# A change to a kernel

A Trainium2 kernel in raw Bass. Each change is traced through the code before it is run; then its result is given, and at the end why.

## The inputs

From the reference program:

~~~python
kernel_name = 'mk_conv_seq_d4_conv_nchw128_r2_a26876'
~~~

The reference program's inputs, by name, type and shape:

~~~text
x: float32 [4, 64, 32, 32]
L0_conv_w1: float32 [64, 64]
L0_conv_b1: float32 [64]
L0_conv_w2: float32 [64, 64]
L0_conv_b2: float32 [64]
L0_conv_w3: float32 [64, 64]
L0_conv_b3: float32 [64]
L0_conv_wd1: float32 [64, 64]
L0_conv_bd1: float32 [64]
L0_conv_wd2: float32 [64, 64]
L0_conv_bd2: float32 [64]
L0_conv_alpha: float32 []
L1_conv_w1: float32 [64, 64, 3, 3]
L1_conv_alpha1: float32 [1]
L1_conv_gamma1: float32 [64]
L1_conv_beta1: float32 [64]
L1_conv_w2: float32 [64, 64, 3, 3]
L1_conv_alpha2: float32 [1]
L1_conv_gamma2: float32 [64]
L1_conv_beta2: float32 [64]
L2_conv_w1: float32 [64, 64, 3, 3]
L2_conv_w2: float32 [64, 64, 3, 3]
L2_conv_gamma1: float32 [64]
L2_conv_beta1: float32 [64]
L2_conv_mean1: float32 [64]
L2_conv_var1: float32 [64]
L2_conv_gamma2: float32 [64]
L2_conv_beta2: float32 [64]
L2_conv_mean2: float32 [64]
L2_conv_var2: float32 [64]
L3_conv_w1: float32 [16, 64]
L3_conv_g1: float32 [16]
L3_conv_b1: float32 [16]
L3_conv_x_min: float32 [16, 4]
L3_conv_x_max: float32 [16, 4]
L3_conv_y_min: float32 [16, 4]
L3_conv_y_max: float32 [16, 4]
L3_conv_g2: float32 [64]
L3_conv_b2: float32 [64]
~~~

## The kernel

This version passes the check below. Parts that the changes do not touch are left out, as marked.

~~~python
from contextlib import ExitStack
import concourse.bass as bass
from concourse import mybir
F32 = mybir.dt.float32
BF16 = mybir.dt.bfloat16
F32R = mybir.dt.float32r
ALU = mybir.AluOpType
ACT = mybir.ActivationFunctionType
AX = mybir.AxisListType
NB, C, H, W = 4, 64, 32, 32
S2 = W // 2
HW = H * W
HALF = H * S2
JT = HW // 128
PITCH = S2 + 1
PAD = 1 + (H + 2) * PITCH + 1
OC, BOX = 16, 4
EPS = 1e-5
MAGIC = 12582912.0
QN, QP = -4.0, 3.0
LEVELS = 15.0
PIECES = 8
LSQ_G = float((C * C * 9 * QP) ** -0.5)
(P_B1, P_B2, P_B3, P_BD1, P_BD2, P_ALPHA, P_LA, P_L1G, P_L1B, P_L2G, P_L2B, P_L2M, P_L2V, P_G1, P_BT1,
 P_G2, P_BT2, P_XMAX, P_XMIN, P_YMAX, P_YMIN, P_W1) = (
    0, 1, 2, 3, 4, 5, 6, 8, 10, 12, 14, 16, 18, 20, 21, 22, 38, 54, 118, 182, 246, 310)
P_COLS = 326
K_ID, K_AVG2, K_AVG8, K_AVGQ, K_IR, K_IR1, K_JW, K_JW1, K_MASK = 0, 128, 256, 384, 512, 544, 576, 608, 640
K_COLS = 644
HEAD = 6
WA_COLS = 640 + HEAD
NA, NBW = 384, 192
WARM = 7
RELU_DVE = (0, 8)
D_AFTER = 3
H_BANK, HT_BANK, AVG_BANK = 6, 4, 5
BANKS = ((6, 4, 5, 0), (7, 1, 2, 3))
def c_after(b):
    return 5
def b_after(b):
    return 1 if b == 0 else 0
def attention_uses():
    uses = [("C", 0), ("B", 0)]
    for b in range(NB):
        for t in range(JT):
            uses.append(("S", b * JT + t))
            if b == 0 and t == 1:
                uses.append(("D", 0))
            if b + 1 < NB and t in (b_after(b), c_after(b), D_AFTER):
                uses.append(({b_after(b): "B", c_after(b): "C", D_AFTER: "D"}[t], b + 1))
    return uses
def build(nc, x, wa, wconv, par, cst, out):
    uses = attention_uses()
    by_act, by_dve = [], []
# ... lines 55 to 59 left out
    with ExitStack() as ctx:
        def sb(name, shape, dt=F32):
            return ctx.enter_context(nc.sbuf_tensor(name, [128] + shape, dt))
        def sem(name):
            return ctx.enter_context(nc.semaphore(name))
        def sems(name, n):
            return [sem(f"{name}{i}") for i in range(n)]
        parm = sb("parm", [P_COLS])
        consts = sb("consts", [K_COLS])
# ... lines 69 to 99 left out
        hmv = sb("hmv", [2])
        h_dev, h_v, h_ve_t, h_recip, h_rstd, h_gain, h_mg = (sb(n, [1]) for n in (
            "h_dev", "h_v", "h_ve_t", "h_recip", "h_rstd", "h_gain", "h_mg"))
        h_a = sb("h_a", [1])
        h_b = sb("h_b", [1])
        st2 = sb("st2", [OC, 6])
        f_mean, f_v, f_recip, f_rstd, f_mg, f_mgr = (sb(n, [OC]) for n in (
            "f_mean", "f_v", "f_recip", "f_rstd", "f_mg", "f_mgr"))
        f_dev = sb("f_dev", [OC, 2])
        f_sq = sb("f_sq", [OC, 2])
        f_a = sb("f_a", [OC])
        f_b = sb("f_b", [OC])
        att = ExitStack()
        def sa(name, shape, dt=F32):
            return att.enter_context(nc.sbuf_tensor(name, [128] + shape, dt))
# ... lines 115 to 138 left out
        hs = sb("hs", [HALF])
        hblk = sb("hblk", [OC, 128])
        edge_buf = [rows_w[:].rearrange("q o n -> q (o n)")] + [box_t[:, i, :] for i in range(3)]
        xf, fo, ts = (box_t[:, i, :].rearrange("q (o n) -> q o n", o=OC) for i in range(3))
        ps = ctx.enter_context(nc.psum_tensor("ps", [128, 8, 512], F32))
        def slot(u):
            n = slot_of[u]
            return ps[:, 2 * n:2 * n + 2, :].rearrange("q a n -> q (a n)")
        y_of = (y1, y2, y3)
        def image(part, b, kh=1, ds=0, q=slice(0, 128)):
            first = 1 + PITCH * kh + ds
            return img[q, part, b, first:first + H * PITCH].rearrange("q (r s) -> q r s", s=PITCH)[:, :, 0:S2]
        def head(p):
            return wbc[:, 256 + p:257 + p]
        def as_rows(t):
            return t.rearrange("q (r s) -> q r s", s=S2)
        x_in = sems("x_in", NB)
        par_in, wa_in, cst_in, wconv_in = (sem(n) for n in ("par_in", "wa_in", "cst_in", "wconv_in"))
# ... lines 157 to 166 left out
        wq_zero, borders_zero, hblk_zero = (sem(n) for n in ("wq_zero", "borders_zero", "hblk_zero"))
# ... lines 168 to 175 left out
        x15_ready, xi_ready = sem("x15_ready"), sem("xi_ready")
        h_raw, h_mv, h_avg, h_var, h_vavg, h_ve, h_sqrt, h_ab, h_ready = (sem(n) for n in (
            "h_raw", "h_mv", "h_avg", "h_var", "h_vavg", "h_ve", "h_sqrt", "h_ab", "h_ready"))
        tr_ready, hblk_act, hblk_dve = sem("tr_ready"), sem("hblk_act"), sem("hblk_dve")
        t_ready, ts_act, f_ready = sem("t_ready"), sem("ts_act"), sem("f_ready")
        xt_ready, xf_ready = sem("xt_ready"), sem("xf_ready")
        f_stat, f_avg, f_sqr, f_vavg, f_ve, f_sqrt, f_bias, f_scale, f_add, f_out = (sem(n) for n in (
            "f_stat", "f_avg", "f_sqr", "f_vavg", "f_ve", "f_sqrt", "f_bias", "f_scale", "f_add", "f_out"))
        chain = sem("dve_chain")
        pchain = sem("pool_chain")
        stored, f_out_dve = sem("stored"), sem("f_out_dve")
        warm = spin[:]
        block = ctx.enter_context(nc.Block())
        @block.sync
        def _(sp):
            sp.dma_start(xd[:, 0, :], x[:, 0:HALF]).then_inc(x_in[0], 16)
            sp.wait_ge(wa_in, 16)
            sp.dma_start(wdd[:], wa[:, 256 + HEAD:WA_COLS]).then_inc(wdd_in, 16)
            sp.dma_start(parm[:], par).then_inc(par_in, 16)
            sp.dma_start(xd[:, 1, :], x[:, HALF:2 * HALF]).then_inc(x_in[1], 16)
            sp.dma_start(consts[:], cst).then_inc(cst_in, 16)
            for b in range(2, NB):
                sp.dma_start(xd[:, b, :], x[:, b * HALF:(b + 1) * HALF]).then_inc(x_in[b], 16)
            sp.dma_start(wraw[:].rearrange("q k n -> q (k n)"), wconv).then_inc(wconv_in, 16)
            for g in range(4):
                by_dve_relu = sum(o < 4 * (g + 1) for o in RELU_DVE)
                sp.wait_ge(f_out, 4 * (g + 1) - by_dve_relu)
                sp.wait_ge(f_out_dve, by_dve_relu)
                sp.dma_start(out[:, 512 * g:512 * (g + 1)],
                             fo[:, 4 * g:4 * g + 4, :].rearrange("q o n -> q (o n)")).then_inc(stored, 16)
            sp.wait_ge(stored, 64)
        @block.tensor
        def _(pe):
            mm = nc.tensor.matmul
            pe.wait_ge(warm_zero, 1)
            def keep_warm(n):
                for _ in range(n):
                    mm(ps[:, 6, :], warm[:, 0:128], warm, start=True, stop=True)
            keep_warm(WARM)
            def wait_slot(n):
                if n >= 3:
                    if uses[n - 3][0] == "D":
                        pe.wait_ge(d_done, by_dve[n - 3])
                    else:
                        pe.wait_ge(act_step, by_act[n - 3])
                        if n == 4:
                            pe.wait_ge(b_first, 2)
            def project(n, kind, b):
# ... lines 224 to 226 left out
                if kind == "C":
                    if b >= 2:
                        pe.wait_ge(gen[0], b - 1)
                    for p in range(2):
# ... lines 231 to 233 left out
                        last = mm(o[across, 0:HALF], wbc[q, 128 + 64 * p:192 + 64 * p], xd[q, b, :],
                                  start=True, stop=True)
                    last.then_inc(bc_ready, 1)
                    return
                if kind == "D" and b == 0:
# ... lines 239 to 271 left out
            def values(g):
                b, t = divmod(g, JT)
                y = ps[:, 6 + b % 2, :]
                if g == 0:
                    mm(y, wds[:], xd[:, b, :], start=True, stop=False)
                pe.wait_ge(dz_ready, g + 1)
                for p in range(2):
                    last = mm(y[64 * p:64 * p + 64, :], dz[:, g % 4, :], probs[:, g % 3, 512 * p:512 * p + 512],
                              start=False, stop=t == JT - 1)
                last.then_inc(pv_done, 1)
# ... lines 282 to 294 left out
            def arrived(k, b, part):
                if k == 3:
                    pe.wait_ge(q_ready, b + 1)
                else:
                    pe.wait_ge((hi_done, lo_done)[part], NB * k + b + 1)
            def main_taps(k, b, part, begin=True):
                arrived(k, b, part)
                for kh in range(3):
                    mm(ps[:, BANKS[k % 2][b], :], wq[:, k, kh, :], image(part, b, kh),
                       start=begin and part == kh == 0, stop=False)
# ... lines 305 to 319 left out
            def swap_images():
                swaps[0] += 2
                pe.wait_ge(sides_done, swaps[0])
            def convolve(k, b, begin=True):
                main_taps(k, b, 0, begin)
                main_taps(k, b, 1, begin)
            def convolve_rest(k):
                side_taps(k, 0, 1)
                convolve(k, 2)
                swap_images()
                side_taps(k, 1, 0, stop=True)
                arrived(k, 3, 0)
                arrived(k, 3, 1)
                side_taps(k, 2, 3, begin=True)
                convolve(k, 3, begin=False)
                swap_images()
                side_taps(k, 3, 2, stop=True)
            def keep_busy(n, bank):
                for _ in range(n):
                    mm(ps[:, bank, :], ident_bf[:], spin[:], start=True, stop=True)
            def average(k):
                spare = BANKS[1 - k][3]
                keep_busy(4, spare)
                pe.wait_ge(bn_mv[k], 1)
                mm(ps[:, BANKS[1 - k][0], 0:2], consts[:, K_AVG2:K_AVG2 + 128], mv[:, k, :],
                   start=True, stop=True).then_inc(bn_avg[k], 1)
                keep_busy((9, 15)[k], spare)
# ... lines 347 to 375 left out
            def residual(b, s):
                col = xi[:, b, :].rearrange("q (r s) -> q r s", s=S2)[:, :, s]
                pick = ident_bf[:].rearrange("q (p o x) -> q p o x", p=2, x=BOX)
                for x_ in range(BOX):
                    last = mm(ps[32 * x_:32 * x_ + 32, BANKS[1][b], 32 * s:32 * s + 32], col, pick[:, :, :, x_],
                              start=True, stop=True)
                return last
            def bottleneck(b):
                pe.wait_ge(xi_ready, b + 1)
                for i in range(3):
                    last = mm(ps[32 * b:32 * b + 32, H_BANK, :], wp[:, i, :], xi[:, b, :], start=i == 0, stop=i == 2)
                return last
            def residuals(b, h):
                for s in range(8 * h, 8 * h + 8):
                    last = residual(b, s)
                last.then_inc(xt_ready, 1)
            bottleneck(0)
            main_taps(3, 2, 0)
# ... lines 394 to 405 left out
            pe.wait_ge(h_mv, 1)
            mm(ps[:, AVG_BANK, 0:2], consts[:, K_AVG8:K_AVG8 + 128], hmv[:], start=True, stop=True).then_inc(h_avg, 1)
            keep_busy(3, BANKS[0][3])
            pe.wait_ge(h_var, 1)
            mm(ps[:, HT_BANK, 0:1], consts[:, K_AVG8:K_AVG8 + 128], h_v[:], start=True, stop=True).then_inc(h_vavg, 1)
            residuals(2, 0)
            residuals(2, 1)
            keep_busy(3, BANKS[0][3])
            pe.wait_ge(h_ready, 1)
            for sq in range(4):
                cols = slice(128 * sq, 128 * sq + 128)
                last = mm(ps[:, HT_BANK, cols], hs[:, cols], consts[:, K_ID:K_ID + 128], start=True, stop=True)
            last.then_inc(tr_ready, 1)
            residuals(3, 0)
            residuals(3, 1)
            keep_busy(2, BANKS[0][3])
            pe.wait_ge(hblk_act, 2)
            pe.wait_ge(hblk_dve, 2)
            pe.wait_ge(rows_ready, PIECES)
            pe.wait_ge(cols_placed, NB)
            def box_rows(g):
                pe.wait_ge(xf_ready, g + 1)
                for o in range(4 * g, 4 * g + 4):
                    last = mm(ps[:, BANKS[1][g], 128 * (o % 4):128 * (o % 4) + 128], hblk[:, o, :], rows_w[:, o, :],
                              start=True, stop=True)
                last.then_inc(t_ready, 1)
            def box_columns(g):
                pe.wait_ge(ts_act, g + 1)
                for o in range(4 * g, 4 * g + 4):
                    for x_ in range(BOX):
                        last = mm(ps[32 * x_:32 * x_ + 32, BANKS[0][g], 128 * (o % 4):128 * (o % 4) + 128],
                                  ts[:, o, 32 * x_:32 * x_ + 32],
                                  cols_blk[:, BOX * o + x_].rearrange("q b j -> q (b j)"), start=True, stop=True)
                last.then_inc(f_ready, 1)
            box_rows(0)
            box_rows(1)
            box_columns(0)
            box_rows(2)
            box_columns(1)
            box_rows(3)
            box_columns(2)
            box_columns(3)
            pe.wait_ge(f_stat, 1)
            avg, means, variances = consts[:, K_AVGQ:K_AVGQ + 128], ps[:, BANKS[1][0], 0:OC], ps[:, BANKS[1][1], 0:OC]
            mm(means, avg, st2[:, :, 1], start=True, stop=False)
            mm(means, avg, st2[:, :, 4], start=False, stop=True).then_inc(f_avg, 1)
            mm(variances, avg, st2[:, :, 2], start=True, stop=False)
            mm(variances, avg, st2[:, :, 5], start=False, stop=False)
            pe.wait_ge(f_sqr, 1)
            mm(variances, avg, f_sq[:, :, 0], start=False, stop=False)
            mm(variances, avg, f_sq[:, :, 1], start=False, stop=True).then_inc(f_vavg, 1)
        @block.scalar
        def _(act):
            act.dma_start(wbc[:], wa[:, 0:256 + HEAD]).then_inc(wa_in, 16)
            def run(o, i, f, **kw):
                return nc.scalar.activation(o, i, f, **kw)
            def b_out(b):
                act.wait_ge(bc_ready, 2 * b + 1)
                run(b32[:, b % 2, :], slot(("B", b)), ACT.Identity, bias=head(P_B1)).then_inc(act_step, 1)
            def c_out(b):
                act.wait_ge(bc_ready, 2 * b + 2)
                run(c32[:, b % 2, :], slot(("C", b))[:, 0:HALF], ACT.Identity, bias=nb2[:], scale=-1.0)\
                    .then_inc(act_step, 1)
            def exponentials(g):
                act.wait_ge(max_ready, g + 1)
                if g >= 3:
                    act.wait_ge(pv_done, g - 2)
                run(probs[:, g % 3, :], slot(("S", g)), ACT.Exp, bias=nmax[:, g:g + 1], scale=-1.0,
                    accum_out=zsum[:, g:g + 1]).then_inc(act_step, 1)
            def image_out(k, b, src, func, **kw):
                run(image(0, b), as_rows(src), func, **kw).then_inc(hi_done, 1)
                run(y_of[k][:, b, :], src, func, **kw).then_inc(gen[k], 1)
            def block0_out(b):
                act.wait_ge(pv_done, JT * (b + 1))
                image_out(0, b, ps[:, 6 + b % 2, :], ACT.Identity, bias=bd[:])
# ... lines 481 to 483 left out
            act.wait_ge(bc_ready, 1)
            run(c32[:, 0, :], slot(("C", 0))[:, 0:HALF], ACT.Identity, bias=nb2[:], scale=-1.0).then_inc(act_step, 1)
            act.wait_ge(bc_ready, 2)
            run(b32[:, 0, HALF:HW], slot(("B", 0))[:, HALF:HW], ACT.Identity, bias=head(P_B1))\
# ... lines 488 to 520 left out
            def inner(b):
                act.wait_ge(conv_done[2], b + 1)
                if b < 2:
                    act.wait_ge(gen[2], b + 3)
                else:
                    act.wait_ge(q_ready, b - 1)
                run(tmp[:, b % 2, :], ps[:, BANKS[0][b], :], ACT.Relu, bias=ev_bias[:, 0:1], scale=ev_scale[:, 0:1])\
                    .then_inc(q_relu, 1)
            def outer_out(b):
                act.wait_ge(sum_ready, b + 1)
                image_out(2, b, tmp[:, b % 2, :], ACT.Relu, bias=bn_b[:, 1:2])
            def scaled(b):
                act.wait_ge(gen[2], b + 1)
                run(x15[:, b, :], y3[:, b, :], ACT.Identity, bias=ev_bias[:, 1:2], scale=LEVELS)\
                    .then_inc(x15_ready, 1)
# ... lines 536 to 547 left out
            def x_out(b):
                act.wait_ge(xt_ready, 2 * (b + 1))
                run(xf[:, :, 32 * b:32 * b + 32], ps[:, BANKS[1][b], :].rearrange("q (j o) -> q o j", o=OC), ACT.Copy,
                    scale=1.0 / LEVELS).then_inc(xf_ready, 1)
            def rows_out(g):
                act.wait_ge(t_ready, g + 1)
                run(ts[:, 4 * g:4 * g + 4, :].rearrange("q o n -> q (o n)"), ps[:, BANKS[1][g], :], ACT.Copy)\
                    .then_inc(ts_act, 1)
            act.wait_ge(rows_ready, PIECES)
            x_out(0)
            x_out(1)
            act.wait_ge(h_ve, 1)
            run(h_rstd[:], h_recip[:], ACT.Sqrt).then_inc(h_sqrt, 1)
            act.wait_ge(h_ab, 2)
            run(hs[:].rearrange("q (s r) -> q r s", r=H), ps[:, H_BANK, :].rearrange("q (r s) -> q r s", s=S2),
                ACT.Relu, bias=h_b[:], scale=h_a[:]).then_inc(h_ready, 1)
            x_out(2)
            act.wait_ge(hblk_zero, 1)
            act.wait_ge(tr_ready, 1)
            for q in range(2):
                rows = slice(32 * q, 32 * q + 32)
                run(hblk[rows, :, rows], ps[rows, HT_BANK, :].rearrange("q (m o) -> q o m", o=OC), ACT.Copy)\
                    .then_inc(hblk_act, 1)
            x_out(3)
            for g in range(4):
                rows_out(g)
            act.wait_ge(f_ve, 1)
            run(f_rstd[:], f_recip[:], ACT.Sqrt).then_inc(f_sqrt, 1)
            act.wait_ge(f_bias, 1)
            for o in range(OC):
                if o not in RELU_DVE:
                    act.wait_ge(f_add, o + 1)
                    run(fo[:, o, :], fo[:, o, :], ACT.Relu, bias=f_b[:, o:o + 1]).then_inc(f_out, 1)
        @block.vector
        def _(dve):
            V = nc.vector
            links = [0]
            def link(ins):
                links[0] += 1
                ins.then_inc(chain, 1)
                dve.wait_ge(chain, links[0])
# ... lines 589 to 594 left out
            dve.wait_ge(wa_in, 16)
            V.tensor_scalar(nb2[:], head(P_B2), -1.0, None, ALU.mult).then_inc(biases, 1)
            V.tensor_tensor(bd[:], head(P_BD1), head(P_BD2), ALU.add).then_inc(biases, 1)
            V.tensor_copy(b3b[:], head(P_B3).to_broadcast([128, 128])).then_inc(w_sum, 1)
            def first_half_of_b():
                dve.wait_ge(bc_ready, 2)
                for cols in (slice(0, 128), slice(128, HALF)):
                    V.tensor_scalar(b32[:, 0, cols], slot(("B", 0))[:, cols], head(P_B1), None, ALU.add)\
                        .then_inc(b_first, 1)
            def value_weights():
                dve.wait_ge(w_fold, 1)
                alpha = head(P_ALPHA)
                V.tensor_scalar(wval[:], ps[:, 7, 0:64], alpha, None, ALU.mult).then_inc(w_val, 1)
                link(V.tensor_scalar(brow[:], ps[:, 7, 64:128], alpha, None, ALU.mult))
            def d_out(b):
                dve.wait_ge(d_ready, b + 1)
                if b >= 2:
                    dve.wait_ge(dz_ready, JT * (b - 1))
                both = slot(("D", b)).rearrange("q (p n) -> q p n", p=2)[:, :, 0:256]
                V.tensor_tensor(d32[:, b % 2].rearrange("q (p t) c -> q p t c", p=2),
                                both.rearrange("q p (t c) -> q p t c", c=C),
                                brow[:].unsqueeze(1).unsqueeze(1).to_broadcast([128, 2, JT // 2, C]), ALU.add)\
                    .then_inc(d_done, 1)
            def normalise(g):
                b, t = divmod(g, JT)
                dve.wait_ge(act_step, act_after[("S", g)])
                V.reciprocal(rz[:, g:g + 1], zsum[:, g:g + 1]).then_inc(rz_ready, 1)
                dve.wait_ge(rz_ready, g + 1)
                if t == 0:
                    dve.wait_ge(d_done, b + 1)
                if g >= 4:
                    dve.wait_ge(pv_done, g - 3)
                V.tensor_scalar(dz[:, g % 4, :], d32[:, b % 2, t, :], rz[:, g:g + 1], None, ALU.mult)\
                    .then_inc(dz_ready, 1)
            def low_part(k, b):
                dve.wait_ge(hi_done, NB * k + b + 1)
                dve.wait_ge(gen[k], b + 1)
                V.tensor_tensor(image(1, b), as_rows(y_of[k][:, b, :]), image(0, b).bitcast(F32), ALU.subtract)\
                    .then_inc(lo_done, 1)
            def place_b(k, src, nbw):
                for half in range(2):
                    q = slice(64 * half, 64 * half + 64)
                    o = slice(64 * (1 - half), 64 * (1 - half) + 64)
                    yield wq[q, k, 3:3 + nbw, o], src[q, NA:NA + 64 * nbw].rearrange("q (a n) -> q a n", n=64)
# ... lines 639 to 649 left out
            def lsq_clip(k):
                dve.wait_ge(wconv_in, 16)
                link(V.tensor_scalar(wtmp[:, k, :], wraw[:, k, :], lsq_r[:, k:k + 1], QP, ALU.mult, ALU.min))
            def lsq_round(k):
                w = wtmp[:, k, :]
                link(V.tensor_scalar(w, w, QN, MAGIC, ALU.max, ALU.add))
            def lsq_main(k):
                dve.wait_ge(wq_zero, 1)
                V.tensor_scalar(wq[:, k, 0:3, :], wtmp[:, k, 0:NA].rearrange("q (a n) -> q a n", n=128), MAGIC, None,
                                ALU.subtract).then_inc(wq_ready[k], 3)
            def lsq_side(k):
                for o, i in place_b(k, wtmp[:, k, :], 3):
                    V.tensor_scalar(o, i, MAGIC, None, ALU.subtract).then_inc(wq_ready[k], 1)
            def tanh_max(k):
                dve.wait_ge(tanh_done, k - 1)
                V.tensor_reduce(wmax[:, k - 2:k - 1], wraw[:, k, 0:NA], AX.X, ALU.max, apply_absolute_value=True)\
                    .then_inc(wmax_part, 1)
            def tanh_scale():
                dve.wait_ge(wmax_done, 1)
                link(V.tensor_scalar(wden[:], wmax_all[:], 2.0, None, ALU.mult))
                link(V.reciprocal(wden[:], wden[:]))
# ... lines 671 to 693 left out
                V.tensor_reduce(nmax[:, i:i + 1], slot(("S", i)), AX.X, ALU.min).then_inc(max_ready, 1)
# ... lines 695 to 739 left out
            def inner_normalisation():
                eg, eb, em = (parm[:, p:p + 2] for p in (P_L2G, P_L2B, P_L2M))
                dve.wait_ge(ev_sqrt, 1)
                link(V.tensor_tensor(ev_gain[:], ev_rstd[:], eg, ALU.mult))
                link(V.tensor_tensor(ev_shift[:], em, ev_gain[:], ALU.mult))
                link(V.tensor_tensor(ev_add[:], eb, ev_shift[:], ALU.subtract))
                link(V.tensor_scalar(ev_bias[:], ev_add[:], LEVELS, None, ALU.mult))
                link(V.tensor_scalar(ev_scale[:, 0:1], ev_gain[:, 0:1], 2.0, None, ALU.mult))
                V.tensor_scalar(ev_scale[:, 1:2], ev_gain[:, 1:2], 2.0 / LEVELS, None, ALU.mult).then_inc(ev_ready, 1)
                dve.wait_ge(ev_ready, 1)
            def link_stats(k, b):
                dve.wait_ge(conv_done[k], b + 1)
                link(V.bn_stats(st[:, k, b, :], ps[:, BANKS[k][b], :]))
# ... lines 753 to 766 left out
            def add_residual(b):
                if b >= 2:
                    dve.wait_ge(gen[2], b - 1)
                V.scalar_tensor_tensor(tmp[:, b % 2, :], ps[:, BANKS[1][b], :], bn_a[:, 1:2], y1[:, b, :],
                                       ALU.mult, ALU.add).then_inc(sum_ready, 1)
            def round_inner(b):
                v = tmp[:, b % 2, :]
                dve.wait_ge(q_relu, b + 1)
                V.tensor_scalar(q_in[:, b % 2, :], v, MAGIC, MAGIC, ALU.add, ALU.subtract).then_inc(q_int, 1)
                dve.wait_ge(q_int, b + 1)
                V.tensor_scalar(image(0, b), as_rows(q_in[:, b % 2, :]), LEVELS, None, ALU.min).then_inc(q_ready, 1)
            def outer(b):
                v = tmpo[:, b % 2, :]
                dve.wait_ge(conv_done[3], b + 1)
                dve.wait_ge(x15_ready, b + 1)
                link(V.scalar_tensor_tensor(v, ps[:, BANKS[1][b], :], ev_scale[:, 1:2], x15[:, b, :],
                                            ALU.mult, ALU.add))
                link(V.tensor_scalar(xi[:, b, :], v, MAGIC, MAGIC, ALU.add, ALU.subtract))
                V.tensor_scalar(xi[:, b, :], xi[:, b, :], 0.0, LEVELS, ALU.max, ALU.min).then_inc(xi_ready, 1)
            add_residual(0)
            add_residual(1)
# ... lines 788 to 806 left out
            link(V.tensor_tensor(h_dev[:], hmv[:, 0:1], ps[:, AVG_BANK, 0:1], ALU.subtract))
            V.scalar_tensor_tensor(h_v[:], h_dev[:], h_dev[:], hmv[:, 1:2], ALU.mult, ALU.add).then_inc(h_var, 1)
            link(V.tensor_scalar(h_gain[:], parm[:, P_G1:P_G1 + 1], 1.0 / LEVELS, None, ALU.mult))
            link(V.scalar_tensor_tensor(h_mg[:], ps[:, AVG_BANK, 0:1], -1.0, h_gain[:], ALU.mult, ALU.mult))
            dve.wait_ge(h_vavg, 1)
            link(V.tensor_scalar(h_ve_t[:], ps[:, HT_BANK, 0:1], LEVELS ** -2, EPS, ALU.mult, ALU.add))
            V.reciprocal(h_recip[:], h_ve_t[:]).then_inc(h_ve, 1)
            dve.wait_ge(h_sqrt, 1)
            V.tensor_tensor(h_a[:], h_rstd[:], h_gain[:], ALU.mult).then_inc(h_ab, 1)
            V.scalar_tensor_tensor(h_b[:], h_mg[:], h_rstd[:], parm[:, P_BT1:P_BT1 + 1], ALU.mult, ALU.add)\
                .then_inc(h_ab, 1)
            dve.wait_ge(hblk_zero, 1)
            dve.wait_ge(tr_ready, 1)
            for q in range(2, 4):
                rows = slice(32 * q, 32 * q + 32)
                V.tensor_copy(hblk[rows, :, rows], ps[rows, HT_BANK, :].rearrange("q (m o) -> q o m", o=OC))\
                    .then_inc(hblk_dve, 1)
            for o in range(OC):
                if o % 4 == 0:
                    dve.wait_ge(f_ready, o // 4 + 1)
                last = V.bn_stats(st2[:, o, :], ps[:, BANKS[0][o // 4], 128 * (o % 4):128 * (o % 4) + 128])
            last.then_inc(f_stat, 1)
            dve.wait_ge(f_avg, 1)
            dve.wait_ge(f_stat, 1)
            link(V.tensor_copy(f_mean[:], ps[:, BANKS[1][0], 0:OC]))
            link(V.tensor_tensor(f_dev[:], st2[:, :, 1:5:3], f_mean[:].unsqueeze(2).to_broadcast([128, OC, 2]),
                                 ALU.subtract))
            V.scalar_tensor_tensor(f_sq[:], f_dev[:], 64.0, f_dev[:], ALU.mult, ALU.mult).then_inc(f_sqr, 1)
            link(V.scalar_tensor_tensor(f_mg[:], f_mean[:], -1.0, parm[:, P_G2:P_G2 + OC], ALU.mult, ALU.mult))
            dve.wait_ge(f_vavg, 1)
            link(V.tensor_scalar(f_v[:], ps[:, BANKS[1][1], 0:OC], 1.0 / 64, EPS, ALU.mult, ALU.add))
            V.reciprocal(f_recip[:], f_v[:]).then_inc(f_ve, 1)
            dve.wait_ge(f_sqrt, 1)
            V.tensor_tensor(f_a[:], f_rstd[:], parm[:, P_G2:P_G2 + OC], ALU.mult).then_inc(f_scale, 1)
            V.tensor_tensor(f_mgr[:], f_mg[:], f_rstd[:], ALU.mult).then_inc(f_scale, 1)
            dve.wait_ge(f_scale, 2)
            dve.wait_ge(xf_ready, NB)
            for o in range(OC):
                V.scalar_tensor_tensor(fo[:, o, :], ps[:, BANKS[0][o // 4], 128 * (o % 4):128 * (o % 4) + 128],
                                       f_a[:, o:o + 1], xf[:, o, :], ALU.mult, ALU.add).then_inc(f_add, 1)
                if o == 0:
                    V.tensor_tensor(f_b[:], f_mgr[:], parm[:, P_BT2:P_BT2 + OC], ALU.add).then_inc(f_bias, 1)
                if o - 1 in RELU_DVE:
                    dve.wait_ge(f_bias, 1)
                    dve.wait_ge(f_add, o)
                    V.tensor_scalar(fo[:, o - 1, :], fo[:, o - 1, :], f_b[:, o - 1:o], 0.0, ALU.add, ALU.max)\
                        .then_inc(f_out_dve, 1)
        @block.gpsimd
        def _(pool):
            G = nc.gpsimd
            links = [0]
            def link(ins):
                links[0] += 1
                ins.then_inc(pchain, 1)
                pool.wait_ge(pchain, links[0])
            G.memset(wq[:].bitcast(F32), 0.0).then_inc(wq_zero, 1)
            pool.wait_ge(wq_zero, 1)
            pool.wait_ge(cst_in, 16)
            G.tensor_copy(ident_bf[:], consts[:, K_ID:K_ID + 128]).then_inc(id_ready, 1)
            pool.wait_ge(id_ready, 1)
            def pieces(t):
                n = C * W // PIECES
                return [t[:, n * p:n * (p + 1)] for p in range(PIECES)]
            def edge(i, offset, table):
                n = C // PIECES
                for p in range(PIECES):
                    G.tensor_tensor(edge_buf[i][:, n * W * p:n * W * (p + 1)].rearrange("q (k j) -> q k j", j=W),
                                    parm[:, offset + n * p:offset + n * (p + 1)].unsqueeze(2).to_broadcast([128, n, W]),
                                    consts[:, table:table + W].unsqueeze(1).to_broadcast([128, n, W]), ALU.add)\
                        .then_inc(edge_sum, 1)
                pool.wait_ge(edge_sum, PIECES * (i + 1))
                for v in pieces(edge_buf[i]):
                    G.tensor_scalar(v, v, 1.0, 0.0, ALU.min, ALU.max).then_inc(edge_clip, 1)
            pool.wait_ge(par_in, 16)
            w1 = parm[:, P_W1:P_W1 + OC]
            link(G.memset(wp[:], 0.0))
            link(G.tensor_copy(w1p[:, 0, :], w1))
            link(G.tensor_tensor(w1f[:], w1, w1p[:, 0, :], ALU.subtract))
            link(G.tensor_copy(w1p[:, 1, :], w1f[:]))
            link(G.tensor_tensor(w1p[:, 2, :], w1f[:], w1p[:, 1, :], ALU.subtract))
            link(G.tensor_copy(wp[0:64, :, 0:OC], w1p[0:64]))
            G.tensor_copy(wp[64:128, :, OC:2 * OC], w1p[64:128]).then_inc(wp_ready, 1)
            pool.wait_ge(wp_ready, 1)
            edge(0, P_XMAX, K_IR1)
            edge(1, P_XMIN, K_IR)
            edge(2, P_YMAX, K_JW1)
            edge(3, P_YMIN, K_JW)
            pool.wait_ge(edge_clip, 4 * PIECES)
            for hi, lo in zip(pieces(edge_buf[2]), pieces(edge_buf[3])):
                G.tensor_tensor(lo, hi, lo, ALU.subtract).then_inc(cols_ready, 1)
            for hi, lo in zip(pieces(edge_buf[0]), pieces(edge_buf[1])):
                G.tensor_tensor(hi, hi, lo, ALU.subtract).then_inc(rows_ready, 1)
            pool.wait_ge(wmax_part, 2)
            G.partition_all_reduce(wmax_all[:], wmax[:], 128, bass.bass_isa.ReduceOp.max).then_inc(wmax_done, 1)
            pool.wait_ge(wmax_done, 1)
            pool.wait_ge(pv_done, NB * JT)
            G.memset(hblk[:], 0.0).then_inc(hblk_zero, 1)
            pool.wait_ge(hblk_zero, 1)
def constants():
    import numpy as np
    k = np.zeros((128, K_COLS), np.float32)
    q = np.arange(128)
    k[:, K_ID:K_ID + 128] = np.eye(128)
    k[:, K_AVG2:K_AVG2 + 128] = (q[:, None] % 64 == q[None] % 64) / 2
    k[:, K_AVG8:K_AVG8 + 128] = (q[:, None] % 16 == q[None] % 16) / 8
    k[:, K_AVGQ:K_AVGQ + 128] = (q[:, None] // 32 == q[None] // 32) / 64
    n = np.arange(32)
    r = q % 32
    w = 8 * (q // 8 % 4) + 2 * (q // 32) + q % 2
    k[:, K_IR:K_IR + 32] = n - r[:, None]
    k[:, K_IR1:K_IR1 + 32] = n - r[:, None] + 1
    k[:, K_JW:K_JW + 32] = n - w[:, None]
    k[:, K_JW1:K_JW1 + 32] = n - w[:, None] + 1
    k[:, K_MASK:K_MASK + 4] = (q[:, None] // 2 % 4) == np.arange(4)
    return k
def kernel(**inputs):
    import numpy as np
    import concourse.bacc as bacc
    from concourse.bass_utils import run_bass_kernel_spmd
    a = {n: np.asarray(v) for n, v in inputs.items()}
    x = a["x"].reshape(NB, C, H, S2, 2).transpose(4, 1, 0, 2, 3).reshape(2 * C, NB * HALF)
    def twice(m, axis=0):
        return np.concatenate([m, m], axis=axis)
    l0 = {n: a["L0_conv_" + n] for n in ("w1", "w2", "w3", "wd1", "wd2")}
    def diagonal(m):
        z = np.zeros_like(m)
        return np.concatenate([np.concatenate([m, z], axis=1), np.concatenate([z, m], axis=1)])
    def column(v, n=1):
        return np.tile(np.ravel(v), n)[:, None]
    head = [column(a["L0_conv_" + n], 2) for n in ("b1", "b2", "b3", "bd1", "bd2")]
    head.append(column(a["L0_conv_alpha"], 128))
    wa = np.concatenate([twice(twice(l0["w1"].T), 1), diagonal(l0["w2"].T)] + head + [
        twice(twice(l0["w3"]), 1), diagonal(l0["wd1"].T), diagonal(l0["wd2"].T)], axis=1)
    def taps(w, picks):
        t = w.transpose(1, 2, 3, 0)
        return np.concatenate([np.concatenate([t[:, kh, kw, :] for kh, kw in picks[p]], axis=1) for p in range(2)])
    col = {(0, 0): 1, (1, 0): 2, (0, 1): 0, (1, 1): 1}
    main = [[(kh, col[i, o]) for kh in range(3) for o in range(2)] for i in range(2)]
    side1 = [[(kh, 2) for kh in range(3)], [(kh, 0) for kh in range(3)]]
    side2 = [[(0, 2), (1, 2), (2, 2)], [(1, 0), (2, 0), (0, 0)]]
    wconv = np.concatenate([taps(a[n], [m + s for m, s in zip(main, side)]) for n, side in (
        ("L1_conv_w1", side1), ("L1_conv_w2", side1), ("L2_conv_w1", side2), ("L2_conv_w2", side2))], axis=1)
    def everywhere(v):
        return np.broadcast_to(np.ravel(v)[None], (128, np.size(v)))
    cols = [column(a["L0_conv_" + n], 2) for n in ("b1", "b2", "b3", "bd1", "bd2")]
    cols += [column(a[n], 128) for n in ("L0_conv_alpha", "L1_conv_alpha1", "L1_conv_alpha2")]
    cols += [column(a["L1_conv_" + n], 2) for n in ("gamma1", "gamma2", "beta1", "beta2")]
    cols += [column(a["L2_conv_" + n], 2) for n in (
        "gamma1", "gamma2", "beta1", "beta2", "mean1", "mean2", "var1", "var2")]
    cols += [column(a["L3_conv_" + n], 8) for n in ("g1", "b1")]
    cols += [np.repeat(a["L3_conv_" + n].reshape(OC, BOX).T, 32, axis=0) for n in ("g2", "b2")]
    cols += [everywhere(a["L3_conv_" + n]) for n in ("x_max", "x_min", "y_max", "y_min")]
    cols.append(twice(a["L3_conv_w1"].T))
    par = np.concatenate(cols, axis=1)
    sent = {"x": x, "wa": wa, "wconv": wconv, "par": par, "cst": constants()}
    sent = {n: np.ascontiguousarray(v) for n, v in sent.items()}
    nc = bacc.Bacc("TRN2", target_bir_lowering=False, num_devices=1)
    args = [nc.dram_tensor(n, v.shape, mybir.dt.from_np(v.dtype), kind="ExternalInput").ap() for n, v in sent.items()]
    args.append(nc.dram_tensor("out", (128, OC * 128), F32, kind="ExternalOutput").ap())
    build(nc, *args)
    r = run_bass_kernel_spmd(nc, [sent], core_ids=[0])
    got = r.results[0]["out"].reshape(BOX, H, OC, NB, W)
    return np.ascontiguousarray(got.transpose(3, 2, 0, 1, 4)).reshape(NB, C, H, W)
~~~

## The check

Each version is built for the chip and then run in the instruction-level simulator with its race detector on. The run must end, and the outputs must be finite and agree with the reference within bounds. A version can fail by a data race, a semaphore race, a deadlock, NaN or inf, wrong values, a read of memory that it has not written, or a refusal by the build. The simulator fills memory that was never written with NaN and refuses most reads of bytes that still belong to an earlier tile.

## Change 1, to the kernel above

~~~diff
--- before.py
+++ after.py
@@ -25,13 +25,16 @@
  P_G2, P_BT2, P_XMAX, P_XMIN, P_YMAX, P_YMIN, P_W1) = (
     0, 1, 2, 3, 4, 5, 6, 8, 10, 12, 14, 16, 18, 20, 21, 22, 38, 54, 118, 182, 246, 310)
 P_COLS = 326
-K_ID, K_AVG2, K_AVG8, K_AVGQ, K_IR, K_IR1, K_JW, K_JW1, K_MASK = 0, 128, 256, 384, 512, 544, 576, 608, 640
-K_COLS = 644
+K_ID, K_AVG2, K_AVG8, K_AVGQ, K_IR, K_IR1, K_JW, K_JW1, K_MASK, K_EPS = (
+    0, 128, 256, 384, 512, 544, 576, 608, 640, 644)
+K_COLS = 645
 HEAD = 6
 WA_COLS = 640 + HEAD
 NA, NBW = 384, 192
 WARM = 7
-RELU_DVE = (0, 8)
+RELU_POOL = (4, 5, 6, 7, 10, 13)
+RELU_DVE = (15,)
+SUM_POOL = (0, 1, 2, 3)
 D_AFTER = 3
 H_BANK, HT_BANK, AVG_BANK = 6, 4, 5
 BANKS = ((6, 4, 5, 0), (7, 1, 2, 3))
@@ -103,8 +106,7 @@
         h_a = sb("h_a", [1])
         h_b = sb("h_b", [1])
         st2 = sb("st2", [OC, 6])
-        f_mean, f_v, f_recip, f_rstd, f_mg, f_mgr = (sb(n, [OC]) for n in (
-            "f_mean", "f_v", "f_recip", "f_rstd", "f_mg", "f_mgr"))
+        f_mean, f_v, f_std, f_rstd, f_mg = (sb(n, [OC]) for n in ("f_mean", "f_v", "f_std", "f_rstd", "f_mg"))
         f_dev = sb("f_dev", [OC, 2])
         f_sq = sb("f_sq", [OC, 2])
         f_a = sb("f_a", [OC])
@@ -145,6 +147,10 @@
             n = slot_of[u]
             return ps[:, 2 * n:2 * n + 2, :].rearrange("q a n -> q (a n)")
         y_of = (y1, y2, y3)
+        def block_copy(q, half, copy):
+            rows, m = slice(32 * q, 32 * q + 32), 32 * q + 16 * half
+            return copy(hblk[rows, :, m:m + 16],
+                        ps[rows, HT_BANK, 256 * half:256 * half + 256].rearrange("q (m o) -> q o m", o=OC))
         def image(part, b, kh=1, ds=0, q=slice(0, 128)):
             first = 1 + PITCH * kh + ds
             return img[q, part, b, first:first + H * PITCH].rearrange("q (r s) -> q r s", s=PITCH)[:, :, 0:S2]
@@ -179,8 +185,9 @@
         tr_ready, hblk_act, hblk_dve = sem("tr_ready"), sem("hblk_act"), sem("hblk_dve")
         t_ready, ts_act, f_ready = sem("t_ready"), sem("ts_act"), sem("f_ready")
         xt_ready, xf_ready = sem("xt_ready"), sem("xf_ready")
-        f_stat, f_avg, f_sqr, f_vavg, f_ve, f_sqrt, f_bias, f_scale, f_add, f_out = (sem(n) for n in (
-            "f_stat", "f_avg", "f_sqr", "f_vavg", "f_ve", "f_sqrt", "f_bias", "f_scale", "f_add", "f_out"))
+        f_stat, f_avg, f_dev_done, f_sqr, f_vavg, f_var, f_sqrt, f_bias, f_scale, f_add = (sem(n) for n in (
+            "f_stat", "f_avg", "f_dev_done", "f_sqr", "f_vavg", "f_var", "f_sqrt", "f_bias", "f_scale", "f_add"))
+        f_lin, f_sum, f_out, f_out_pool = sem("f_lin"), sem("f_sum"), sem("f_out"), sem("f_out_pool")
         chain = sem("dve_chain")
         pchain = sem("pool_chain")
         stored, f_out_dve = sem("stored"), sem("f_out_dve")
@@ -198,9 +205,14 @@
                 sp.dma_start(xd[:, b, :], x[:, b * HALF:(b + 1) * HALF]).then_inc(x_in[b], 16)
             sp.dma_start(wraw[:].rearrange("q k n -> q (k n)"), wconv).then_inc(wconv_in, 16)
             for g in range(4):
-                by_dve_relu = sum(o < 4 * (g + 1) for o in RELU_DVE)
-                sp.wait_ge(f_out, 4 * (g + 1) - by_dve_relu)
-                sp.wait_ge(f_out_dve, by_dve_relu)
+                done = range(4 * (g + 1))
+                by_dve = sum(o in RELU_DVE for o in done)
+                by_pool = sum(o in RELU_POOL or o in SUM_POOL for o in done)
+                sp.wait_ge(f_out_pool, by_pool)
+                if len(done) > by_dve + by_pool:
+                    sp.wait_ge(f_out, len(done) - by_dve - by_pool)
+                if by_dve:
+                    sp.wait_ge(f_out_dve, by_dve)
                 sp.dma_start(out[:, 512 * g:512 * (g + 1)],
                              fo[:, 4 * g:4 * g + 4, :].rearrange("q o n -> q (o n)")).then_inc(stored, 16)
             sp.wait_ge(stored, 64)
@@ -410,17 +422,19 @@
             mm(ps[:, HT_BANK, 0:1], consts[:, K_AVG8:K_AVG8 + 128], h_v[:], start=True, stop=True).then_inc(h_vavg, 1)
             residuals(2, 0)
             residuals(2, 1)
-            keep_busy(3, BANKS[0][3])
-            pe.wait_ge(h_ready, 1)
+            residuals(3, 0)
+            keep_busy(1, BANKS[0][3])
             for sq in range(4):
+                if sq % 2 == 0:
+                    pe.wait_ge(h_ready, sq // 2 + 1)
                 cols = slice(128 * sq, 128 * sq + 128)
                 last = mm(ps[:, HT_BANK, cols], hs[:, cols], consts[:, K_ID:K_ID + 128], start=True, stop=True)
-            last.then_inc(tr_ready, 1)
-            residuals(3, 0)
+                if sq % 2:
+                    last.then_inc(tr_ready, 1)
             residuals(3, 1)
             keep_busy(2, BANKS[0][3])
-            pe.wait_ge(hblk_act, 2)
-            pe.wait_ge(hblk_dve, 2)
+            pe.wait_ge(hblk_act, 4)
+            pe.wait_ge(hblk_dve, 4)
             pe.wait_ge(rows_ready, PIECES)
             pe.wait_ge(cols_placed, NB)
             def box_rows(g):
@@ -436,24 +450,29 @@
                         last = mm(ps[32 * x_:32 * x_ + 32, BANKS[0][g], 128 * (o % 4):128 * (o % 4) + 128],
                                   ts[:, o, 32 * x_:32 * x_ + 32],
                                   cols_blk[:, BOX * o + x_].rearrange("q b j -> q (b j)"), start=True, stop=True)
-                last.then_inc(f_ready, 1)
+                    last.then_inc(f_ready, 1)
+            def final_means(h):
+                pe.wait_ge(f_stat, h + 1)
+                mm(ps[:, BANKS[1][h], 0:48], consts[:, K_AVGQ:K_AVGQ + 128],
+                   st2[:, 8 * h:8 * h + 8, :].rearrange("q o n -> q (o n)"), start=True, stop=True).then_inc(f_avg, 1)
+            def final_variances(h):
+                pe.wait_ge(f_sqr, h + 1)
+                mm(ps[:, BANKS[1][h], 64:80], consts[:, K_AVGQ:K_AVGQ + 128],
+                   f_sq[:, 8 * h:8 * h + 8, :].rearrange("q o n -> q (o n)"), start=True, stop=False)
+                mm(ps[:, BANKS[1][h], 64:80], consts[:, K_AVGQ:K_AVGQ + 128],
+                   st2[:, 8 * h:8 * h + 8, 2:6:3], start=False, stop=True).then_inc(f_vavg, 1)
             box_rows(0)
             box_rows(1)
             box_columns(0)
+            box_columns(1)
             box_rows(2)
-            box_columns(1)
+            final_means(0)
             box_rows(3)
+            final_variances(0)
             box_columns(2)
             box_columns(3)
-            pe.wait_ge(f_stat, 1)
-            avg, means, variances = consts[:, K_AVGQ:K_AVGQ + 128], ps[:, BANKS[1][0], 0:OC], ps[:, BANKS[1][1], 0:OC]
-            mm(means, avg, st2[:, :, 1], start=True, stop=False)
-            mm(means, avg, st2[:, :, 4], start=False, stop=True).then_inc(f_avg, 1)
-            mm(variances, avg, st2[:, :, 2], start=True, stop=False)
-            mm(variances, avg, st2[:, :, 5], start=False, stop=False)
-            pe.wait_ge(f_sqr, 1)
-            mm(variances, avg, f_sq[:, :, 0], start=False, stop=False)
-            mm(variances, avg, f_sq[:, :, 1], start=False, stop=True).then_inc(f_vavg, 1)
+            final_means(1)
+            final_variances(1)
         @block.scalar
         def _(act):
             act.dma_start(wbc[:], wa[:, 0:256 + HEAD]).then_inc(wa_in, 16)
@@ -559,24 +578,38 @@
             act.wait_ge(h_ve, 1)
             run(h_rstd[:], h_recip[:], ACT.Sqrt).then_inc(h_sqrt, 1)
             act.wait_ge(h_ab, 2)
-            run(hs[:].rearrange("q (s r) -> q r s", r=H), ps[:, H_BANK, :].rearrange("q (r s) -> q r s", s=S2),
-                ACT.Relu, bias=h_b[:], scale=h_a[:]).then_inc(h_ready, 1)
+            for half in range(2):
+                s_ = slice(8 * half, 8 * half + 8)
+                run(hs[:].rearrange("q (s r) -> q s r", r=H)[:, s_, :],
+                    ps[:, H_BANK, :].rearrange("q (r s) -> q s r", s=S2)[:, s_, :],
+                    ACT.Relu, bias=h_b[:], scale=h_a[:]).then_inc(h_ready, 1)
+            act.wait_ge(hblk_zero, 1)
+            for half in range(2):
+                act.wait_ge(tr_ready, half + 1)
+                for q in range(2):
+                    block_copy(q, half, lambda o, i: run(o, i, ACT.Copy)).then_inc(hblk_act, 1)
             x_out(2)
-            act.wait_ge(hblk_zero, 1)
-            act.wait_ge(tr_ready, 1)
-            for q in range(2):
-                rows = slice(32 * q, 32 * q + 32)
-                run(hblk[rows, :, rows], ps[rows, HT_BANK, :].rearrange("q (m o) -> q o m", o=OC), ACT.Copy)\
-                    .then_inc(hblk_act, 1)
+            rows_out(0)
             x_out(3)
-            for g in range(4):
-                rows_out(g)
-            act.wait_ge(f_ve, 1)
-            run(f_rstd[:], f_recip[:], ACT.Sqrt).then_inc(f_sqrt, 1)
+            rows_out(1)
+            rows_out(2)
+            rows_out(3)
+            def final_sqrt(h):
+                act.wait_ge(f_var, h + 1)
+                run(f_std[:, 8 * h:8 * h + 8], f_v[:, 8 * h:8 * h + 8], ACT.Sqrt, bias=consts[:, K_EPS:K_EPS + 1],
+                    scale=1.0 / 64).then_inc(f_sqrt, 1)
+            act.wait_ge(cst_in, 16)
+            final_sqrt(0)
+            act.wait_ge(f_scale, 1)
             act.wait_ge(f_bias, 1)
+            for o in SUM_POOL:
+                run(fo[:, o, :], ps[:, BANKS[0][o // 4], 128 * (o % 4):128 * (o % 4) + 128], ACT.Identity,
+                    bias=f_b[:, o:o + 1], scale=f_a[:, o:o + 1]).then_inc(f_lin, 1)
+            final_sqrt(1)
+            act.wait_ge(f_bias, 2)
             for o in range(OC):
-                if o not in RELU_DVE:
-                    act.wait_ge(f_add, o + 1)
+                if o not in RELU_DVE + RELU_POOL + SUM_POOL:
+                    act.wait_ge(f_add, o + 1 - len(SUM_POOL))
                     run(fo[:, o, :], fo[:, o, :], ACT.Relu, bias=f_b[:, o:o + 1]).then_inc(f_out, 1)
         @block.vector
         def _(dve):
@@ -816,41 +849,77 @@
             V.scalar_tensor_tensor(h_b[:], h_mg[:], h_rstd[:], parm[:, P_BT1:P_BT1 + 1], ALU.mult, ALU.add)\
                 .then_inc(h_ab, 1)
             dve.wait_ge(hblk_zero, 1)
-            dve.wait_ge(tr_ready, 1)
-            for q in range(2, 4):
-                rows = slice(32 * q, 32 * q + 32)
-                V.tensor_copy(hblk[rows, :, rows], ps[rows, HT_BANK, :].rearrange("q (m o) -> q o m", o=OC))\
-                    .then_inc(hblk_dve, 1)
-            for o in range(OC):
-                if o % 4 == 0:
-                    dve.wait_ge(f_ready, o // 4 + 1)
-                last = V.bn_stats(st2[:, o, :], ps[:, BANKS[0][o // 4], 128 * (o % 4):128 * (o % 4) + 128])
+            for half in range(2):
+                dve.wait_ge(tr_ready, half + 1)
+                for q in range(2, 4):
+                    block_copy(q, half, V.tensor_copy).then_inc(hblk_dve, 1)
+            def box(o):
+                return ps[:, BANKS[0][o // 4], 128 * (o % 4):128 * (o % 4) + 128]
+            def final_stats(o):
+                dve.wait_ge(f_ready, o + 1)
+                return V.bn_stats(st2[:, o, :], box(o))
+            def eight(h):
+                return slice(8 * h, 8 * h + 8)
+            def both(h, first, n=3):
+                return ps[:, BANKS[1][h], first:first + 8 * n].rearrange("q (o n) -> q o n", n=n)
+            def final_deviations(h):
+                c = eight(h)
+                dve.wait_ge(f_avg, h + 1)
+                dve.wait_ge(f_stat, h + 1)
+                link(V.tensor_reduce(f_mean[:, c], both(h, 0, 6)[:, :, 1:5:3], AX.X, ALU.add))
+                V.tensor_tensor(f_dev[:, c], st2[:, c, 1:5:3], f_mean[:, c].unsqueeze(2).to_broadcast([128, 8, 2]),
+                                ALU.subtract).then_inc(f_dev_done, 1)
+                dve.wait_ge(f_dev_done, h + 1)
+                V.scalar_tensor_tensor(f_sq[:, c], f_dev[:, c], 64.0, f_dev[:, c], ALU.mult, ALU.mult)\
+                    .then_inc(f_sqr, 1)
+            def final_variance(h):
+                dve.wait_ge(f_vavg, h + 1)
+                V.tensor_reduce(f_v[:, eight(h)], both(h, 64, 2), AX.X, ALU.add).then_inc(f_var, 1)
+            def final_scale(h):
+                c, p = eight(h), slice(P_G2 + 8 * h, P_G2 + 8 * h + 8)
+                dve.wait_ge(f_sqrt, h + 1)
+                link(V.reciprocal(f_rstd[:, c], f_std[:, c]))
+                V.tensor_tensor(f_a[:, c], f_rstd[:, c], parm[:, p], ALU.mult).then_inc(f_scale, 1)
+                dve.wait_ge(f_scale, h + 1)
+            def final_shift(h):
+                c, p = eight(h), slice(P_BT2 + 8 * h, P_BT2 + 8 * h + 8)
+                link(V.tensor_tensor(f_mg[:, c], f_mean[:, c], f_a[:, c], ALU.mult))
+                V.tensor_tensor(f_b[:, c], parm[:, p], f_mg[:, c], ALU.subtract).then_inc(f_bias, 1)
+            def final_sum(o):
+                V.scalar_tensor_tensor(fo[:, o, :], box(o), f_a[:, o:o + 1], xf[:, o, :], ALU.mult, ALU.add)\
+                    .then_inc(f_add, 1)
+            def final_relu(o):
+                dve.wait_ge(f_bias, 2)
+                dve.wait_ge(f_add, o + 1 - len(SUM_POOL))
+                V.tensor_scalar(fo[:, o, :], fo[:, o, :], f_b[:, o:o + 1], 0.0, ALU.add, ALU.max)\
+                    .then_inc(f_out_dve, 1)
+            for o in range(8):
+                last = final_stats(o)
             last.then_inc(f_stat, 1)
-            dve.wait_ge(f_avg, 1)
-            dve.wait_ge(f_stat, 1)
-            link(V.tensor_copy(f_mean[:], ps[:, BANKS[1][0], 0:OC]))
-            link(V.tensor_tensor(f_dev[:], st2[:, :, 1:5:3], f_mean[:].unsqueeze(2).to_broadcast([128, OC, 2]),
-                                 ALU.subtract))
-            V.scalar_tensor_tensor(f_sq[:], f_dev[:], 64.0, f_dev[:], ALU.mult, ALU.mult).then_inc(f_sqr, 1)
-            link(V.scalar_tensor_tensor(f_mg[:], f_mean[:], -1.0, parm[:, P_G2:P_G2 + OC], ALU.mult, ALU.mult))
-            dve.wait_ge(f_vavg, 1)
-            link(V.tensor_scalar(f_v[:], ps[:, BANKS[1][1], 0:OC], 1.0 / 64, EPS, ALU.mult, ALU.add))
-            V.reciprocal(f_recip[:], f_v[:]).then_inc(f_ve, 1)
-            dve.wait_ge(f_sqrt, 1)
-            V.tensor_tensor(f_a[:], f_rstd[:], parm[:, P_G2:P_G2 + OC], ALU.mult).then_inc(f_scale, 1)
-            V.tensor_tensor(f_mgr[:], f_mg[:], f_rstd[:], ALU.mult).then_inc(f_scale, 1)
-            dve.wait_ge(f_scale, 2)
+            final_deviations(0)
+            for o in range(8, 12):
+                final_stats(o)
+            final_variance(0)
+            final_stats(12)
+            final_stats(13)
+            final_scale(0)
+            final_shift(0)
+            final_stats(14)
+            final_stats(15).then_inc(f_stat, 1)
             dve.wait_ge(xf_ready, NB)
-            for o in range(OC):
-                V.scalar_tensor_tensor(fo[:, o, :], ps[:, BANKS[0][o // 4], 128 * (o % 4):128 * (o % 4) + 128],
-                                       f_a[:, o:o + 1], xf[:, o, :], ALU.mult, ALU.add).then_inc(f_add, 1)
-                if o == 0:
-                    V.tensor_tensor(f_b[:], f_mgr[:], parm[:, P_BT2:P_BT2 + OC], ALU.add).then_inc(f_bias, 1)
-                if o - 1 in RELU_DVE:
-                    dve.wait_ge(f_bias, 1)
-                    dve.wait_ge(f_add, o)
-                    V.tensor_scalar(fo[:, o - 1, :], fo[:, o - 1, :], f_b[:, o - 1:o], 0.0, ALU.add, ALU.max)\
-                        .then_inc(f_out_dve, 1)
+            final_sum(4)
+            final_sum(5)
+            final_deviations(1)
+            final_sum(6)
+            final_sum(7)
+            final_variance(1)
+            final_scale(1)
+            final_sum(8)
+            final_shift(1)
+            for o in range(9, OC):
+                final_sum(o)
+            for o in RELU_DVE:
+                final_relu(o)
         @block.gpsimd
         def _(pool):
             G = nc.gpsimd
@@ -902,6 +971,21 @@
             pool.wait_ge(pv_done, NB * JT)
             G.memset(hblk[:], 0.0).then_inc(hblk_zero, 1)
             pool.wait_ge(hblk_zero, 1)
+            def pool_sum(o):
+                pool.wait_ge(f_lin, SUM_POOL.index(o) + 1)
+                G.tensor_tensor(fo[:, o, :], fo[:, o, :], xf[:, o, :], ALU.add).then_inc(f_sum, 1)
+                pool.wait_ge(f_sum, SUM_POOL.index(o) + 1)
+                G.tensor_scalar(fo[:, o, :], fo[:, o, :], 0.0, None, ALU.max).then_inc(f_out_pool, 1)
+            def pool_relu(o):
+                pool.wait_ge(f_bias, o // 8 + 1)
+                pool.wait_ge(f_add, o + 1 - len(SUM_POOL))
+                G.tensor_scalar(fo[:, o, :], fo[:, o, :], f_b[:, o:o + 1], 0.0, ALU.add, ALU.max)\
+                    .then_inc(f_out_pool, 1)
+            pool.wait_ge(xf_ready, NB)
+            for o in SUM_POOL:
+                pool_sum(o)
+            for o in RELU_POOL:
+                pool_relu(o)
 def constants():
     import numpy as np
     k = np.zeros((128, K_COLS), np.float32)
@@ -918,6 +1002,7 @@
     k[:, K_JW:K_JW + 32] = n - w[:, None]
     k[:, K_JW1:K_JW1 + 32] = n - w[:, None] + 1
     k[:, K_MASK:K_MASK + 4] = (q[:, None] // 2 % 4) == np.arange(4)
+    k[:, K_EPS] = EPS
     return k
 def kernel(**inputs):
     import numpy as np
~~~

### Trace

1. The hunks in order.
- Constants: `K_EPS` is column 644 and `K_COLS` becomes 645. New tuples are `RELU_POOL`, `RELU_DVE = (15,)` and `SUM_POOL`.
- Buffers: `f_std` appears; `f_recip` and `f_mgr` go.
- `block_copy` copies 256 columns of `HT_BANK` (bank 4) to half of one `hblk` block.
- Semaphores: `f_dev_done`, `f_var`, `f_lin`, `f_sum`, `f_out_pool` are new; `f_ve` goes.
- Sync: three output counts per group.
- PE: the transpose is split over `h_ready` 1 and 2 with `tr_ready` 1 and 2; `f_ready` rises per `o`; means and variances go by halves in banks 7 and 1.
- ACT: `hs` by halves, copies by halves, `rows_out` moved, `final_sqrt`, four linear outputs.
- DVE: statistics by halves, sums for o = 4 to 15, one relu.
- Pool: sums for 0 to 3 and relus for 4, 5, 6, 7, 10, 13.
- Host: `k[:, K_EPS] = EPS`.

2. Is the epsilon column present before use? `consts` and `cst` both take 645 columns, the host fills column 644, and ACT has `act.wait_ge(cst_in, 16)` before `final_sqrt(0)`. That wait closes it.

3. Do the output counts agree? For g = 0, done = 4, by_pool = 4. For g = 1, by_pool = 8 and no other wait is needed. For g = 2, by_pool = 9 (o = 10 added) and `f_out` is 3, for o = 8, 9, 11 in that order. For g = 3, by_pool = 10, `f_out` 5 (12 and 14 added), `f_out_dve` 1. Pool order 0..3, 4..7, 10, 13 makes each count name the right boxes.

4. Do the `f_add` thresholds hold? DVE sums run 4, 5, 6, 7, 8, then 9 to 15, always ascending. Box o is increment o − 3, and the waits use `o + 1 - len(SUM_POOL)`, equal to o − 3. Box 15 waits 12. Closed.

5. Could the queues deadlock? PE runs rows 0, rows 1, columns 0, columns 1, rows 2, means 0, rows 3, variances 0, columns 2 and 3. Rows 2 needs `xf_ready` 3, from `x_out(2)`, which waits `xt_ready` 6; those residuals are issued early. `x_out(3)` waits 8, met by `residuals(3, 1)` before the `hblk` waits. ACT then gives `rows_out(1)`, (2), (3). Means 0 needs `f_stat` 1, which needs `f_ready` 8 after columns 1. Variances 0 needs `f_sqr` 1, which DVE gives before stats 8. Stats 8 to 11 need columns 2, whose `ts_act` 3 comes before ACT reaches `final_sqrt(0)`. The second half is `f_avg` 2, `f_sqr` 2, `f_vavg` 2, `f_var` 2, `f_sqrt` 2. DVE gives `f_bias` 1 before sum 4. No cycle appears.

6. Is the arithmetic the same? `final_means` averages six statistics of eight boxes into columns 0:48, and the reduce over `1:5:3` adds entries 1 and 4, as before. Variances are `f_sq` plus entries 2 and 5 in columns 64:80, started on `f_sq` and accumulated by the second product; the reduce adds the pair. Scale 1/64 and bias EPS under the root, then the reciprocal, give the earlier rstd. `f_b` is beta − mean·a. The start flag at columns 64:80 clears bits and not the mean data, as the Trainium skill's PSUM page states. The values agree.

7. Are banks 7 and 1 free for the means? `rows_out(0)` reads bank 7 and columns 0 waits `ts_act` 1; `rows_out(1)` reads bank 1 and columns 1 waits 2. Within a half, the variance write waits `f_sqr`, which follows DVE's read of the mean. Closed for both halves.

8. Do ACT and DVE collide in the final sums? ACT reads o = 0..3, all in bank 6. DVE by then reads banks 5, 0, 4 or 1; its bank 6 reads ended before `f_stat` 1, long before `f_bias` 1. They stay apart.

9. Do Pool's operands hold? It touches `fo`, `xf` and `f_b`, all SBUF, after `f_lin`, `xf_ready`, `f_sum`, `f_bias` and `f_add`. `f_b` columns 0..7 are final at `f_bias` 1. Legal and ordered.

10. Is bank 4 exclusive during the split transpose? ACT writes `hs` half 0 (`h_ready` 1), then half 1 (`h_ready` 2), then waits `tr_ready` 1 and copies from columns 0:256 of bank 4 in quadrants 0 and 1. DVE copies quadrants 2 and 3 on the same value. PE signals `tr_ready` 1 after sq = 1 and then waits only `pe.wait_ge(h_ready, sq // 2 + 1)`, that is 2. The products for sq = 2 and 3 write columns 256:512 of bank 4 on all partitions. Nothing makes them wait for `hblk_act` or `hblk_dve`; those waits come only before `box_rows`. So PE's write and the half 0 reads are unordered in one bank and quadrant. The bytes are disjoint, but the Trainium skill's PSUM page makes the collision one of bank and quadrant, not of address, with disjoint columns measured to raise it. The removed code signalled `tr_ready` once, after all four products.

11. Is there a second such place? `last.then_inc(f_ready, 1)` now fires inside the `o` loop. After o = 0, `f_ready` is 1 and DVE runs `bn_stats` on bank 6, columns 0:128, while PE writes o = 1 into columns 128:256 of bank 6 across four column tiles. The middle trip o = 9 in bank 5 and the trip o = 14 in bank 0 behave likewise. Formerly a bank was read only after its four boxes were done. No wait on DVE sits between PE's boxes of one group.

12. The left out lines (lsq_scales, normalisation, project, scores, side_taps, tanh_weights) are outside these paths.

13. Weighing: counts, arithmetic, queue order and operands hold. What remains are two unordered PE-write against reader pairs inside one PSUM bank, the bank 4 transpose met first and the per-box statistics next. No byte overlaps, so only a check at bank grain would object, which keeps a pass possible. The forecast is a PSUM bank conflict, reported as a data race.

Verdict before the run: it fails with a data race (chance of passing: 42 in 100).

### Result

The version failed with a data race.

~~~text
PsumBankConflict: PSUM bank conflict (core 0): DVE READ(ps) and the earlier PE WRITE(ps) both use PSUM bank 4, partitions 64-95, and nothing orders them: the earlier instruction is PE instruction #708 and engine DVE is only synchronized with PE instructions through #706.
Prior Instruction I-946 :  PE Matmult out=[dt.float32@ps_set+2432:[[4096, 128], [1, 128]]] in=[dt.float32@consts_set:[[645, 128], [1, 128]], dt.float32@hs_set+384:[[512, 128], [1, 128]]] start_tensor_calc=True stop_tensor_calc=True tile_size=(128, 128) tile_position=(0, 0)  update:S[tr_ready]++1
Current Instruction I-1814 : DVE TensorCopy wait:S[tr_ready]>=1 out=[dt.float32@hblk_set+131136:[[2048, 32], [128, 16], [1, 16]]] in=[dt.float32@ps_set+264192:[[4096, 32], [1, 16], [16, 16]]]  update:S[hblk_dve]++1
~~~

## Trying a fix

Step 10 found it: I-946 reads `hs_set+384`, so it is sq = 3 writing bank 4, while I-1814 copies partitions 64-95 after only `tr_ready>=1`. PE #708 lies beyond the ordered #706. Step 11's per-box `f_ready` is the same slip and is mended too.

~~~diff
--- before.py
+++ after.py
@@ -151,5 +151,6 @@
             rows, m = slice(32 * q, 32 * q + 32), 32 * q + 16 * half
             return copy(hblk[rows, :, m:m + 16],
-                        ps[rows, HT_BANK, 256 * half:256 * half + 256].rearrange("q (m o) -> q o m", o=OC))
+                        ps[rows, (HT_BANK, AVG_BANK)[half], 256 * half:256 * half + 256]
+                        .rearrange("q (m o) -> q o m", o=OC))
         def image(part, b, kh=1, ds=0, q=slice(0, 128)):
             first = 1 + PITCH * kh + ds
@@ -429,5 +430,6 @@
                     pe.wait_ge(h_ready, sq // 2 + 1)
                 cols = slice(128 * sq, 128 * sq + 128)
-                last = mm(ps[:, HT_BANK, cols], hs[:, cols], consts[:, K_ID:K_ID + 128], start=True, stop=True)
+                last = mm(ps[:, (HT_BANK, AVG_BANK)[sq // 2], cols], hs[:, cols], consts[:, K_ID:K_ID + 128],
+                          start=True, stop=True)
                 if sq % 2:
                     last.then_inc(tr_ready, 1)
@@ -857,5 +859,5 @@
                 return ps[:, BANKS[0][o // 4], 128 * (o % 4):128 * (o % 4) + 128]
             def final_stats(o):
-                dve.wait_ge(f_ready, o + 1)
+                dve.wait_ge(f_ready, 4 * (o // 4) + 4)
                 return V.bn_stats(st2[:, o, :], box(o))
             def eight(h):
~~~

Half 1 now goes to bank 5, so half 0 can be copied from bank 4 meanwhile. DVE's last printed read of bank 5 feeds `h_mg` and precedes `h_ab` and `h_ready`; `box_columns(2)` writes it after both `hblk` counts reach 4. Statistics wait for 4, 8, 12 or 16 boxes, and PE needs no later DVE result to reach those counts. A further conflict through left-out lines is the remaining risk. Chance of passing: 87 in 100.

The patched version passed the check.

The pass shows that the three hunks together satisfy the check; the mend of the transpose (the first two) and that of the statistics (the third) were not run apart, and the patched version was not run on a chip. The patch cures the fault. It keeps the split transpose, but gives up statistics of one box beside products of the next in its bank. `h_mg` is not the last printed read of bank 5: `box(o)` reads it for boxes 8 to 11, after `box_columns(2)`.

## Why change 1 failed

The deciding rule, from the Trainium skill's PSUM page and the message, is that engines are kept apart by bank and quadrant, not by address. Before the change, `tr_ready` rose only after all four products, and `f_ready` only after a bank's four boxes. The page measured `PSUM_COLLISION` at disjoint columns and mostly wrong data in colliding reads, so on a chip both can occur when the accesses overlap in time.

The trace in hindsight. The forecast was right, and step 10 decided it. The doubt in step 13 whether the check works at bank grain is settled: the message objects to a write at columns 384:512 against a read of columns 0:256. Step 11's second fault follows from the same rule, but no run showed it: the first run stopped at bank 4, and the patched version mends both places at once.

To carry over. When one completion signal for a PSUM bank is split into earlier partial signals, check each later write of the writer into that bank and quadrant, even at disjoint columns: either the released reader on another engine waits for it, or the write waits for that read to end.
